# A change to a kernel

A Trainium2 kernel in Tile. Each change is traced through the code before it is run; then its result is given, and at the end why.

## The inputs

From the reference program:

~~~python
kernel_name = 'mk_gnn_preln_d1_gnn_r8_1a4c0d'
_drawn_inputs = setup_inputs
def setup_inputs(seed: int=0):
    np.random.seed(seed)
    _w = jnp.asarray
    def _rec_inputs():
        import jax
        import jax.numpy as jnp
        _gk = jax.random.key(seed)
        x = -0.0005121 + 1.001 * jax.random.normal(jax.random.fold_in(_gk, 1), (6250, 64), jnp.float32)
        _s = jax.random.randint(jax.random.fold_in(_gk, 2), (100000,), 0, 6250, jnp.int32)
        _d = jax.random.randint(jax.random.fold_in(_gk, 3), (100000,), 0, 6250, jnp.int32)
        _loop = jnp.arange(6250, dtype=jnp.int32)
        src = jnp.concatenate([_s, _d, _loop])
        dst = jnp.concatenate([_d, _s, _loop])
        _o = jnp.argsort(dst, stable=True)
        src = src[_o]
        dst = dst[_o]
        edge_attr_64 = -8.16379e-05 + 0.999858 * jax.random.normal(jax.random.fold_in(_gk, 12), (206250, 64), jnp.float32)
        return (x, src, dst, edge_attr_64)
    x, src, dst, edge_attr_64 = _rec_inputs()
    def _L0_gnn_setup():
        import jax, jax.numpy as jnp
        import numpy as np
        N_NODES = 6250
        N_EDGES = 200000
        HID = 64
        key = jax.random.key(seed)
        ks = jax.random.split(key, 8)
        node_feat = jax.random.normal(ks[0], (N_NODES, HID), dtype=jnp.float32)
        edge_feat = jax.random.normal(ks[1], (N_EDGES, HID), dtype=jnp.float32)
        src = jax.random.randint(ks[2], (N_EDGES,), 0, N_NODES, dtype=jnp.int32)
        dst = jax.random.randint(ks[3], (N_EDGES,), 0, N_NODES, dtype=jnp.int32)
        s1 = 1.0 / np.sqrt(HID)
        s2 = 1.0 / np.sqrt(2 * HID)
        W1 = jax.random.uniform(ks[4], (HID, 2 * HID), jnp.float32, -s1, s1)
        b1 = jax.random.uniform(ks[5], (2 * HID,), jnp.float32, -s1, s1)
        W2 = jax.random.uniform(ks[6], (2 * HID, HID), jnp.float32, -s2, s2)
        b2 = jax.random.uniform(ks[7], (HID,), jnp.float32, -s2, s2)
        return {'node_feat': node_feat, 'edge_feat': edge_feat, 'src': src, 'dst': dst, 'W1': W1, 'b1': b1, 'W2': W2, 'b2': b2}
    _L0_gnn_all = _L0_gnn_setup()
    _L0_gnn_in = {k: v for k, v in _L0_gnn_all.items() if k in ('W1', 'b1', 'W2', 'b2')}
    del _L0_gnn_all
    return {'x': x, 'src': src, 'dst': dst, 'edge_attr_64': edge_attr_64, 'L0_gnn_W1': _L0_gnn_in['W1'], 'L0_gnn_b1': _L0_gnn_in['b1'], 'L0_gnn_W2': _L0_gnn_in['W2'], 'L0_gnn_b2': _L0_gnn_in['b2']}
def setup_inputs(seed=0):
    import zlib
    import numpy as np
    out = dict(_drawn_inputs(seed))
    spreads = {}
    factors = {'L0_gnn_b1': 7.07, 'L0_gnn_b2': 3.761}
    for name, (base, spread) in spreads.items():
        noise = np.random.default_rng([zlib.crc32(name.encode()), seed]).standard_normal(out[name].shape)
        drawn = base * np.exp(spread * noise) if base else spread * noise
        out[name] = jnp.asarray(drawn.astype(out[name].dtype))
    for name, factor in factors.items():
        out[name] = (out[name] * factor).astype(out[name].dtype)
    return out
~~~

## The kernel

This version passes the check below. Parts that the changes do not touch are left out, as marked.

~~~python
import struct
from contextlib import ExitStack
import concourse.bass as bass
import concourse.tile as tile
from concourse import mybir
from concourse.bass import ds
from concourse.masks import make_identity
from concourse._compat import with_exitstack
F32 = mybir.dt.float32
BF16 = mybir.dt.bfloat16
I32 = mybir.dt.int32
I16 = mybir.dt.int16
# ... lines 13 to 16 left out
OP = mybir.AluOpType
AX = mybir.AxisListType
PSUM = bass.MemoryType.PSUM
P = 128
N = 6250
E = 206250
D = 64
# ... lines 24 to 26 left out
J = 8
G = -(-E // (P * J))
GN = 256
GB = 2
W = 42
CN = 42
JQ = 4
JP = 3
CT = JQ * JP
# ... lines 36 to 38 left out
WQ = 18
QP = 32
assert WQ <= QP and JQ * QP == 128 and QS[-1] + WQ == CN
# ... lines 42 to 48 stand in the diff
assert (E - (G - 1) * P * J) <= P * JL and J % JL == 0
HI = 49
LO_BITS = 7
DST_BITS = 13
V = 3
SLOTS = 127
# ... lines 55 to 61 stand in the diff
FRESH = 8
SC = ST * V
TURNS = (13, 8, 3)
# ... lines 65 to 67 left out
SECOND = (10, 11, 12, 13, 14, 15, 16)
PART = (0, 0, 12, 12, 24, 24, 36, 36, HI)
CHUNKS = ((9, 9), (11, 11), (13, 13))
# ... lines 71 to 85 stand in the diff
NWIN = TILES - NX
NS = NWIN * V
IC = -(-NWIN // P)
# ... lines 89 to 91 left out
CV = CN // V
assert NC * CN == NS and BN % CN == 0 and CV * V == CN and NX == CV
RC = P // JQ
NT = -(-NC // RC)
L1 = 256
NR = GN * P * J // L1 // P
Q1 = 64
QA = Q1 + P
assert Q1 % 32 == 0 and Q1 + 96 <= GA < QA
# ... lines 101 to 104 left out
WE = 4
MARK = 0x4300
DIGIT_BITS = 0x4200
# ... lines 108 to 121 stand in the diff
OPENING_US = 8.0
def four_bytes(byte):
    return struct.unpack("<f", bytes([byte] * 4))[0]
@with_exitstack
def gnn_kernel(ctx: ExitStack, tc: tile.TileContext, x, src_t, dst_t, dst_g, edge, w1, b1, w2, b2, out):
    nc = tc.nc
    start = [b * BN - (NX * V if b > SB else 0) for b in range(NW)] + [NS]
    while start[-1] < N:
        start.append(min(start[-1] + BN, N))
# ... lines 131 to 135 left out
    def columns_of_block(b):
        return BN if b < NW - 1 else BTL * V
    def block_of(n):
        b = min(n // STEPS, NW - 1)
        return b, n - b * STEPS
    consts = ctx.enter_context(tc.tile_pool(name="consts", bufs=1))
    dram = ctx.enter_context(tc.tile_pool(name="dram", bufs=1, space=bass.MemoryType.DRAM))
    ps = ctx.enter_context(tc.tile_pool(name="ps", bufs=2, space=PSUM))
    work = ctx.enter_context(tc.tile_pool(name="work", bufs=2))
    small = ctx.enter_context(tc.tile_pool(name="small", bufs=1))
    table = dram.tile([HI * P, D], F32, name="table")
    packed = dram.tile([QA * P * J, 1], I32, name="packed")
    packed_1 = dram.tile([(Q1 + 1) * P * J, 1], I32, name="packed_1")
    agg = consts.tile([P, ACOLS], F32, name="sums")
    h2 = consts.tile([P, HI, 2 * D], F32R, name="h2")
    kq = consts.tile([P, 2, R, 2, 2], BF16, name="kq")
    kv = consts.tile([P, R, 2, 2], BF16, name="kv")
    hotb = consts.tile([P, HOTS, HT, (WS + WL) * A8], I32, name="hotb")
    late = ctx.enter_context(tc.tile_pool(name="late", bufs=1))
    pools = [tc.tile_pool(name=n, bufs=1, reuse_waits="tile") for n in ("lists", "other")]
# ... lines 156 to 169 stand in the diff
    nc.gpsimd.memset(xl[:, HI - 1, :], 0.0)
    thirds = [(0, 16), (16, 32), (32, HI)]
    def load_x(k, queue):
        h0, h1 = thirds[k]
        h1 = min(h1, HI - 1)
        queue.dma_start(xl[:, h0:h1, :], x[h0 * P:h1 * P, :].rearrange("(h l) d -> l h d", l=P))
# ... lines 176 to 180 left out
    starts = small.tile([1, NT * RC], F32, name="starts")
    nc.vector.memset(starts, 0.0)
    ones = consts.tile([P, P], F32, name="ones")
# ... lines 184 to 190 stand in the diff
    srcl = pr.tile([P, 2, P, J], I32, name="srcl")
    for part, z in ((srcl[Q1:Q1 + 32, 0], zero[Q1:Q1 + 32]), (srcl[96:, 1], zero[96:])):
        nc.scalar.activation(part.rearrange("q p j -> q (p j)"), z.to_broadcast([32, P * J]), AF.Copy,
                             bias=float(FAR << DST_BITS))
    HW = V * P
    iota_hw = small.tile([P, IC + 1], F32, name="iota_hw")
    nc.gpsimd.iota(iota_hw, pattern=[[HW, IC + 1]], base=0, channel_multiplier=0,
                   allow_small_or_imprecise_dtypes=True)
    iota_v = pr.tile([P, P], F32, name="iota_v")
    nc.gpsimd.iota(iota_v, pattern=[[V, P]], base=-HW, channel_multiplier=0,
                   allow_small_or_imprecise_dtypes=True)
    nfirst = small.tile([P, IC], F32, name="nfirst")
    nc.gpsimd.iota(nfirst, pattern=[[HW, IC]], base=0, channel_multiplier=V,
# ... lines 204 to 208 left out
    iota = consts.tile([P, WR], F32, name="iota")
    nc.gpsimd.iota(iota, pattern=[[1, WR]], base=0, channel_multiplier=0,
# ... lines 211 to 218 left out
    for k, of in enumerate((1.0 - W, 0.5, WQ - 0.5)):
        nc.gpsimd.memset(edge_w[:, k:k + 1], of)
    needed = small.tile([1, GP], F32, name="needed")
    nc.gpsimd.iota(needed, pattern=[[31, GP]], base=NEED_P, channel_multiplier=0,
                   allow_small_or_imprecise_dtypes=True)
    begins_i = pr.tile([P, NC], I32, name="begins_i")
# ... lines 225 to 231 stand in the diff
    iota_q = small.tile([P, CQ], I16, name="iota_q")
    nc.gpsimd.iota(iota_q, pattern=[[CN, CQ]], base=CN - 1, channel_multiplier=0)
    select = consts.tile([P, W], F32, name="select")
    nc.gpsimd.memset(select, 1.0)
    for q in range(JQ):
# ... lines 237 to 241 left out
    below = small.tile([P, P], BF16, name="below")
    nc.gpsimd.affine_select(below, onesb, pattern=[[1, P]], compare_op=OP.is_gt, fill=0.0,
                            base=0, channel_multiplier=-1)
# ... lines 245 to 258 stand in the diff
    less = pr.tile([P, NR, P], BF16, tag="less", name="less")
    nc.vector.tensor_tensor(less, rest.unsqueeze(2).to_broadcast([P, NR, P]),
                            iota_v.unsqueeze(1).to_broadcast([P, NR, P]), op=OP.is_lt)
    pf = ps.tile([P, IC], F32, tag="po", name="pf", bufs=1)
    for c in range(NR):
        nc.tensor.matmul(pf, minus, from_hw[:, c, :IC], start=(c == 0), stop=False)
# ... lines 265 to 273 stand in the diff
    nhalf = small.tile([P, IC], F32, name="nhalf")
    nc.vector.tensor_scalar(nhalf, nfirst, -1.0, 0.5, op0=OP.mult, op1=OP.add)
    inside = small.tile([P, PC + 1], F32, name="inside")
# ... lines 277 to 289 left out
    first_i = small.tile([P, IC], I32, name="first_i")
    rows_of = {}
    def fetch_row(i):
        at = rows_at + i * L1 if i < 11 else squares_at + (i - 11) * L1
        rows_of[i] = agg[:, at:at + L1].bitcast(I32)
        gather(rows_of[i], dst_g.rearrange("q h (r k) -> (q h r) k", k=L1), row_i[:, i:i + 1])
    def seek(i0, n):
        for i in range(i0, i0 + n):
            nc.scalar.activation(agg[:, junk_at:junk_at + L1 // 2].bitcast(BF16), rows_of[i], AF.Sign,
                                 bias=nhalf[:, i:i + 1], accum_out=first[:, i, 1:2])
    def place(i0, n):
        to = first[:, i0:i0 + n, 0]
        nc.vector.scalar_tensor_tensor(to, first[:, i0:i0 + n, 1], -0.5, middle[:, i0:i0 + n],
                                       op0=OP.mult, op1=OP.add)
        nc.vector.tensor_tensor(first_i[:, i0:i0 + n], to, limit[:, i0:i0 + n], op=OP.min)
    rel = consts.tile([P, NT * RC, JQ, JP], BF16, name="rel")
    dst_p = consts.tile([P, GP, J], I32, name="dst_p")
    rel_p = dst_p.bitcast(F32)
    base_i = consts.tile([1, GP], I32, name="base_i")
    row2 = small.tile([P, GP], F32, name="row2")
    starts_i = small.tile([1, NC], I32, name="starts_i")
    cols = small.tile([P, NT + 1], F32, name="cols")
    cols_i = small.tile([P, NT], I32, name="cols_i")
# ... lines 313 to 320 left out
    def chunk_rows(c0, c1):
        px = known.pop(("s", c0))
        s = starts[:, c0:c1]
        nc.vector.tensor_scalar(s, px[:1, :c1 - c0], float(G * P * J - CE), None, op0=OP.min)
        nc.vector.tensor_copy(starts_i[:, c0:c1], s)
    def chunk_quarters(t0, t1):
        n = (t1 - t0) * RC
        assert n <= JP * RC
        quarters = late.tile([P, JP * RC, JQ], F32, tag="dstq", bufs=2, name="quarters")[0:1, :n]
        nc.vector.tensor_tensor(quarters, starts[:, t0 * RC:t1 * RC].unsqueeze(2).to_broadcast([1, n, JQ]),
                                row_e.unsqueeze(1).to_broadcast([1, n, JQ]), op=OP.add)
        known["q", t0] = quarters
    def chunk_columns(t0, t1, tag="po", bufs=1):
        px = ps.tile([P, NT + 1], F32, tag=tag, name="pcols", bufs=bufs)
        quarters = known.pop(("q", t0))
        rows = [(t, quarters[:, (t - t0) * RC:(t - t0 + 1) * RC, :]) for t in range(t0, t1)]
        if t0 == 0:
            rows.append((NT, row_n))
        for t, of in rows:
# ... lines 340 to 388 left out
    def load(u):
        for k in range(GB):
            load_chunk(u, k)
    hot_of = {}
    by_node = {}
# ... lines 394 to 402 left out
        at = (i * GB + c) * D
# ... lines 404 to 412 left out
        by_node[b] = spare["by_node"]
        nc.vector.tensor_copy(by_node[b][:, :n], bank[:, :n])
    def ring_runs(b, a, z):
        if b % 2 == 0:
            return [(a, z, a)]
        own = FRESH * SC
# ... lines 419 to 432 left out
    def tiles_of(g):
        return J if g < G - 1 else JL
    to_add = []
    done_at = [0] * G
    def add_sums():
        for g, pa in to_add:
            done_at[g] = max(made)
            to = agg[:, ds(bases.pop(g), W)]
# ... lines 441 to 448 left out
    def sum_group(g, tiles):
        b = g % GB
        pa = bank[:, 512 - GB * W:].rearrange("p (b w) -> p b w", b=GB)[:, b, :]
        hot = hot_g.pop(g)
# ... lines 453 to 470 left out
    def norm_mean(k):
        h0, h1 = thirds[k]
        nc.vector.tensor_reduce(mean[:, h0:h1], xh[:, h0:h1], AX.X, OP.add)
    def norm_center(k):
        h0, h1 = thirds[k]
        nc.vector.scalar_tensor_tensor(xh[:, h0:h1], wide(mean, h0, h1), -1.0 / D, xh[:, h0:h1], op0=OP.mult, op1=OP.add)
        part = agg[:, squares_at + h0 * D:squares_at + h1 * D].rearrange("p (h d) -> p h d", d=D)
        nc.scalar.activation(part, xh[:, h0:h1], AF.Square)
        squares[k] = part
    def norm_var(k):
        h0, h1 = thirds[k]
        nc.vector.tensor_reduce(var[:, h0:h1], squares.pop(k), AX.X, OP.add)
    def norm_root():
        nc.vector.tensor_scalar(var, var, 1.0 / D, EPS, op0=OP.mult, op1=OP.add)
        nc.scalar.activation(t, var, AF.Sqrt)
    def norm_scale():
# ... lines 487 to 489 left out
        nc.vector.tensor_scalar(t, t, -0.5, 1.5, op0=OP.mult, op1=OP.add)
        nc.vector.tensor_tensor(rs, rs, t, op=OP.mult)
    def norm_h(k):
        h0, h1 = thirds[k]
        nc.vector.scalar_tensor_tensor(xh[:, h0:h1], xh[:, h0:h1], 0.0, wide(rs, h0, h1), op0=OP.max, op1=OP.mult)
        nc.sync.dma_start(table.rearrange("(l h) d -> l h d", l=P)[:, h0:h1, :], xh[:, h0:h1])
    uppers = {}
    def split_upper(k):
        h0, h1 = thirds[k]
        at = squares_at + 4 * L1 + h0 * D
        upper = agg[:, at:at + (h1 - h0) * D].rearrange("p (h d) -> p h d", d=D)
        nc.vector.tensor_scalar(upper.bitcast(I32), xh[:, h0:h1].bitcast(I32), -4096, None, op0=OP.bitwise_and)
        nc.scalar.activation(h2[:, h0:h1, :D], upper, AF.Copy)
        uppers[k] = upper
    def split_lower(k):
        h0, h1 = thirds[k]
        nc.vector.tensor_tensor(h2[:, h0:h1, D:], xh[:, h0:h1], uppers.pop(k), op=OP.subtract)
    def clear(k, n):
        c = start[SB + 1]
        a, z = c + (ACOLS - c) * k // n, c + (ACOLS - c) * (k + 1) // n
        nc.scalar.activation(agg[:, a:z], zero.to_broadcast([P, z - a]), AF.Copy)
# ... lines 511 to 515 left out
    parts = [(0, Q1), (Q1, GA)]
    srcf = src.bitcast(F32)
    pts = {}
    def src_turn(k):
        a, z = parts[k]
        nc.scalar.activation(srcf[:, a * J:z * J], src[:, a * J:z * J], AF.Copy)
# ... lines 522 to 524 left out
    def src_copy(k):
        a, z = parts[k]
        nc.scalar.activation(srcl[:z - a, k], pts[k][:z - a].rearrange("q j p -> q p j"), AF.Copy)
# ... lines 528 to 537 left out
    nc.sync.dma_start(src[:, Q1 * J:], src_t[:, Q1 * J:GA * J])
    nc.sync.dma_start(dstn[:, 1], dst_rows[Q1:QA])
    norm_mean(1)
# ... lines 541 to 547 stand in the diff
    seek(0, 2)
    norm_var(0)
    place(0, 2)
    norm_center(2)
    norm_var(1)
    seek(2, 2)
# ... lines 554 to 556 left out
    seek(4, 3)
    nc.scalar.activation(row2, pe, AF.Copy)
    w1s = consts.tile([P, HID], F32, name="w1s")
    nc.sync.dma_start(w1s[:D, :], w1)
    nc.sync.dma_start(w1s[D:, :], w1)
    w2s = consts.tile([HID, D], F32, name="w2s")
# ... lines 563 to 565 left out
    b2s = consts.tile([NP, D], F32, name="b2s")
    nc.sync.dma_start(b2s, b2.partition_broadcast(NP))
    src_p = consts.tile([P, GP * J], I32, name="src_p")
    nc.sync.dma_start(src_p, src_t[:, GA * J:])
    nc.sync.dma_start(dst_p, dst_t.rearrange("p (g j) -> p g j", j=J)[:, GA:, :])
    for e in range(J // JL):
        part, of = slice(e * P * JL // J, (e + 1) * P * JL // J), slice((G - 1) * J + e * JL, (G - 1) * J + (e + 1) * JL)
        nc.sync.dma_start(src_p[part, (GP - 1) * J:(GP - 1) * J + JL], src_t[:P * JL // J, of])
        nc.sync.dma_start(dst_p[part, GP - 1, :JL], dst_t[:P * JL // J, of])
    src_copy(1)
    def table_rows(index, tmp):
        nc.vector.tensor_scalar(tmp, index, LO_BITS, None, op0=OP.logical_shift_right)
        nc.vector.tensor_scalar(index, index, P - 1, None, op0=OP.bitwise_and)
        nc.vector.scalar_tensor_tensor(index, index, float(HI), tmp, op0=OP.mult, op1=OP.add)
    def find_groups():
        nc.vector.tensor_scalar(base_i, row2[0:1, :], 0.0, float(N - 1), op0=OP.max, op1=OP.min)
        nc.vector.tensor_tensor(rel_p, dst_p, row2.unsqueeze(2).to_broadcast([P, GP, J]), op=OP.subtract)
    words_of = {}
    def fetch_words(i0, n, p, index):
        words_of[i0] = late.tile([P, 2, P], I32, name="words", bufs=2)
# ... lines 586 to 591 left out
    def unpack(i0, n, p, base, checked):
        words = words_of.pop(i0)[:p, :n]
        code = late.tile([P, 3, 2, 2, P], I16, name="code")
        both = code[:p, 0, :, :n]
# ... lines 596 to 602 stand in the diff
            nc.vector.tensor_scalar(both[:, 1], low, LO_BITS, (1 << DST_BITS - LO_BITS) - 1,
                                    op0=OP.logical_shift_right, op1=OP.bitwise_and)
            nc.vector.tensor_scalar(node, words, DST_BITS, None, op0=OP.logical_shift_right)
        def offsets():
            for i in range(n):
                nc.vector.tensor_scalar(near[:, i], node[:, i], base[:, i:i + 1], float(V),
                                        op0=OP.subtract, op1=OP.min)
            nc.vector.tensor_scalar(near, near, -1.0, 1.0, op0=OP.max, op1=OP.add)
        def inside_of():
            nc.vector.tensor_scalar(near, near, V, None, op0=OP.bitwise_and)
            nc.vector.tensor_scalar(other[:checked, :, :SLOTS], near[:checked, :, :SLOTS], 0.0, 0.0, op0=OP.is_gt,
                                    op1=OP.add, accum_out=inside[:checked, at_k:at_k + 1])
# ... lines 615 to 632 left out
    def turn_values(i, p):
        code = unpacked.pop(i)
# ... lines 635 to 638 left out
    def in_ring(cols):
        for a, z, col in cols:
            while a < z:
# ... lines 642 to 644 left out
    def key_copies(i, q, cols):
        pk = turned["k", i] if q == 0 else turned.pop(("k", i))
        for a, n, at in in_ring(cols):
            nc.scalar.activation(
                kq[:, q, at:at + n].rearrange("s i k o -> s (i k) o"),
                pk[:, q, a:a + n].rearrange("s i k -> s (i k)").unsqueeze(2).to_broadcast([P, 2 * n, 2]),
                AF.Copy)
    def value_powers(i, cols):
        pw = turned.pop(("v", i))
        for a, n, at in in_ring(cols):
            nc.scalar.activation(
                kv[:, at:at + n].rearrange("s i k o -> s (i k) o"),
                pw[:, a:a + n].rearrange("s i k -> s (i k)").unsqueeze(2).to_broadcast([P, 2 * n, 2]),
                AF.Copy)
# ... lines 659 to 664 left out
    def unpack_pair(i0):
        n = min(2, IC - i0)
        return unpack(i0, n, P, nfirst[:, i0:i0 + n], min(P, NWIN - i0 * P) if n == 1 else P)
# ... lines 668 to 696 left out
    def second_picks():
        flag, ends, prk = flags["flag"], flags["ends"], flags.pop("rank")
        fl = small.tile([P, 4, IC], F32, name="fl")
        rank, one = fl[:, 0, :], fl[:, 1, :]
        of = fl[:, 2:4, :].rearrange("p a i -> p i a")
        nc.vector.tensor_scalar(of[:, :, 0], nfirst, float(V), None, op0=OP.add)
        nc.vector.tensor_scalar(of[:, :, 1], ends[:, :IC], float(SLOTS), float(EA), op0=OP.add, op1=OP.min)
        nc.vector.tensor_scalar(one, nfirst, float(DUMP), None, op0=OP.subtract)
        nc.vector.scalar_tensor_tensor(rank, prk, 1.0, flag, op0=OP.add, op1=OP.mult)
        pick = late.tile([P, IC, NX], F32, tag="part", name="pick")
        nc.vector.tensor_tensor(pick, rank.unsqueeze(2).to_broadcast([P, IC, NX]),
                                iota[:, 1:NX + 1].unsqueeze(1).to_broadcast([P, IC, NX]), op=OP.is_equal)
        flags["pick"], flags["of"], flags["one"] = pick, of, one
    def second_words():
        pick, of, one = flags["pick"], flags["of"], flags["one"]
        pxn = ps.tile([P, 2 + NX], F32, tag="po", name="pxn", bufs=1)
        px, pn = pxn[:, :2], pxn[:, 2:]
        for i in range(IC):
            nc.tensor.matmul(px[:NX, :], pick[:, i, :], of[:, i, :], start=(i == 0), stop=(i == IC - 1))
# ... lines 716 to 718 left out
    def second_found():
        px, pn = flags.pop("found")
        second_i = small.tile([NX, 1], I32, name="second_i")
        nc.vector.tensor_copy(second_i, px[:NX, 1:2])
        nc.vector.tensor_scalar(second_b, px[:NX, 0:1], float(V), None, op0=OP.subtract)
        nc.vector.tensor_scalar(second_n, pn[:1, :], float(DUMP), float(DUMP), op0=OP.add, op1=OP.min)
        flags["i"] = second_i
    def second_fetch():
        queue.insert(0, (WORDS_US / 2, lambda: fetch_words(2 * PC, 1, NX, [flags.pop("i")[:, :]])))
# ... lines 728 to 731 left out
    def outside(k):
        over = ps.tile([P, 512], F32, tag="po", name="over", bufs=1)[:, :GP * J]
# ... lines 734 to 742 left out
    def limits():
        nc.vector.tensor_reduce(sums_of[:, 0:1], bad[:, :2], AX.X, OP.add)
        nc.vector.tensor_reduce(sums_of[:, 1:2], inside, AX.X, OP.add)
        nc.vector.tensor_reduce(sums_of[:, 2:3], bad[:, 2:], AX.X, OP.add)
# ... lines 747 to 751 left out
    odd_i = small.tile([1, 1], I32, name="odd_i")
    def limits_found():
        pb = known.pop("b")
        nc.vector.tensor_scalar(found[:, 0:1], pb[:1, 0:1], 0.0, None, op0=OP.is_gt)
        nc.vector.tensor_scalar(found[:, 1:2], pb[:1, 1:2], float(EA), None, op0=OP.not_equal)
        nc.vector.tensor_scalar(found[:, 2:3], pb[:1, 2:3], 2.0 * EA, None, op0=OP.not_equal)
# ... lines 758 to 764 stand in the diff
    def encode(k):
        c, n = k * EB % R, min(EB, TILES - k * EB)
        at = work.tile([P, EB, 2, A8], BF16, name="at", bufs=1)
        of = work.tile([P, EB, 2, WE], BF16, name="of", bufs=1)
        for to, iota_k, m, key in ((at, iota_a, A8, kq[:, 0]), (of, iota_w, WE, kq[:, 1])):
            nc.vector.tensor_tensor(
                to[:, :n].rearrange("s i k (m o) -> s (i k) m o", o=2),
# ... lines 772 to 774 left out
        pairs_of = of[:, :n].rearrange("s i k (m o) -> s (i k) m o", o=2)
        nc.vector.tensor_tensor(pairs_of, pairs_of, kv[:, c:c + n].rearrange("s i k o -> s (i k) o").unsqueeze(2)
                                .to_broadcast([P, 2 * n, WE // 2, 2]), op=OP.mult)
        codes[k] = at, of
    def rows_of_tiles(j):
        if j * HT >= TILES:
            return
        at, of = codes[j * HT // EB]
        o, n = j * HT % EB, min(HT, TILES - j * HT)
        hot = hotb[:, j % HOTS]
        for k, c, m in ((0, 0, WS), (1, WS * A8, WL)):
            nc.vector.tensor_tensor(
                hot[:SLOTS, :n, c:c + m * A8].rearrange("s i (w a) -> s i w a", a=A8),
                at[:SLOTS, o:o + n, k].unsqueeze(2).to_broadcast([SLOTS, n, m, A8]),
                of[:SLOTS, o:o + n, k, :m].unsqueeze(3).to_broadcast([SLOTS, n, m, A8]), op=OP.mult)
        hots[j] = hot.bitcast(F8)
    def count(n):
        t0 = (n - 1) * ST
        m = min(PAIR, TILES - t0)
        pc = ps.tile([P, 1024], F32, tag="pc", name="pc")
        for j in range(m):
            hot = hots[(t0 + j) // HT][:, (t0 + j) % HT]
            nc.tensor.matmul(pc[:, j * WPC:j * WPC + HI], hot[:, :P], hot[:, P:P + HI], start=True, stop=True)
        b, s = block_of(n - 1)
        own = HI - (BY_VECTOR if n == NSTEP - 1 else 0)
        of = pc.bitcast(U8).rearrange("p (m h k) -> p h m k", h=WPC, k=4)
# ... lines 801 to 807 stand in the diff
        if a == 0:
            pvs[b] = ps.tile([P, 512], F32, tag="pv", name="pv")[:, :columns_of_block(b)]
        c = ring_from(b)
        for h in range(a, z):
            nc.tensor.matmul(pvs[b], h2[:, h, :], ring[:, h, c:c + columns_of_block(b)], start=(h == 0), stop=(h == HI - 1))
    after = consts.tile([P, HI * D], F32, tag="x", name="after")
    XB = 4
    spare = {}
    at = [0]
    def cut(n):
        at[0] += n
        assert at[0] <= HI * D
        return after[:, at[0] - n:at[0]]
    kept = [(b, min(b + XB, NW), b // XB % 2) for b in range(0, NW, XB)] + [(NW, NB, 2)]
    xs = [cut(n * 2 * D)[:NP].rearrange("p (b k d) -> p b k d", b=n, k=2) for n in (XB, XB, NB - NW)]
# ... lines 823 to 825 left out
    spare["by_node"] = cut(BN // CN * D)
    tail = cut(NX * V)
    hids.append(spare["by_node"][:, :BN])
    hots_p = [cut(J * W) for _ in range(GB)]
    hids.append(hots_p[0][:, :BN])
    spare["hotp"] = [a.rearrange("p (j w) -> p j w", j=J) for a in hots_p]
    SECONDS = [(SB + 1) * STEPS + FRESH + 1 + 4 * k for k in range(-(-NX // 2))]
    def add_products(b):
        pv = pvs.pop(b)
        n = nodes(b)
        for a, z, c in at_columns(b, 0, n):
            to = agg[:, start[b] + a:start[b] + z]
            if b <= SB:
                nc.vector.tensor_copy(to, pv[:, c:c + z - a])
            else:
                nc.vector.tensor_tensor(to, to, pv[:, c:c + z - a], op=OP.add)
        if b == SB:
            for a, z, c in at_columns(b, n, n + NX * V):
                nc.vector.tensor_copy(tail[:, a - n:z - n], pv[:, c:c + z - a])
    def add_seconds(k):
        n = min(2, NX - k)
        node = nc.values_load_multi_w_load_instructions(
            second_n[0:1, k:k + n], engines=[mybir.EngineType.DVE], min_val=0, max_val=DUMP,
            skip_runtime_bounds_check_because="sums of a node's number and 0, at most DUMP by a min")[1]
        for j in range(n):
            to = agg[:, ds(node[j], V)]
            nc.vector.tensor_tensor(to, to, tail[:, (k + j) * V:(k + j + 1) * V], op=OP.add)
    def residual(g):
        b0, b1, slot = kept[g]
        assert all(b in stored for k in range(g) if kept[k][2] == slot for b in range(*kept[k][:2]))
        b = b0
        while b < b1:
            z = b + 1
            while z < b1 and pairs[z] == pairs[b]:
                z += 1
            to = xs[slot][:, b - b0:z - b0]
            if pairs[b] < NP:
                nc.vector.memset(to[pairs[b] // 64 * 64:], 0.0)
            nc.sync.dma_start(to[:pairs[b]], x[start[b]:start[z], :].rearrange("(b p k) d -> p b k d", p=pairs[b], k=2))
            b = z
    def add_b2(g):
        b0, b1, slot = kept[g]
        n = 2 * (b1 - b0)
        biased.update(range(b0, b1))
        to = xs[slot][:, :b1 - b0].rearrange("p b k d -> p (b k) d")
        nc.vector.tensor_tensor(to, to, b2s.unsqueeze(1).to_broadcast([NP, n, D]), op=OP.add)
# ... lines 872 to 874 left out
    def mlp_hidden(b, k=0):
        n = start[b + 1] - start[b]
        made[b >= NW] = start[b + 1]
# ... lines 878 to 881 left out
    def mlp_product(b, k=0):
        hid = outs[b]
        po = ps.tile([P, 2, D], F32, tag="pc" if k else "po", name="po", bufs=2 if k else 1)
# ... lines 885 to 887 left out
    def mlp_add(b):
        assert b in biased
        y = xs_of[b][:pairs[b]]
        nc.vector.tensor_tensor(y, outs.pop(b)[:pairs[b]], y, op=OP.add)
    def mlp_store(b):
# ... lines 893 to 898 stand in the diff
        rows = edge[g * P * J:g * P * J + P * n, :].rearrange("(p e j) d -> e p (j d)", e=J // n, j=n)
        for e in range(J // n):
            nc.sync.dma_start(parts_of[g][e * P * n // J:(e + 1) * P * n // J, :n].rearrange("p j d -> p (j d)"),
                              rows[e])
# ... lines 903 to 913 stand in the diff
        while queue and pool[0] <= us:
# ... lines 915 to 925 stand in the diff
    for i in range(7, IC):
        fetch_row(i)
    norm_scale()
    for f in unpack_pair(0):
        f()
    turn(0, P, columns(0))
    place(2, 5)
# ... lines 933 to 937 left out
    chunk_starts(0, 2 * RC, "pc", 2)
    encode(0)
    rows_of_tiles(0)
    chunk_rows(0, 2 * RC)
    chunk_quarters(0, 2)
    chunk_columns(0, 2, "pc", 2)
    seek(7, 4)
    pools[0].__exit__(None, None, None)
    ring = ctx.enter_context(pools[1]).tile([P, HI, (STEPS + FRESH) * SC], F32R, name="ring")
    def first_loads():
# ... lines 948 to 962 stand in the diff
        87: [lambda: chunk_starts(2 * RC, NC)],
        89: [lambda: chunk_rows(2 * RC, NC)],
        90: [lambda: chunk_quarters(2, NT)],
# ... lines 966 to 973 stand in the diff
    for n in range(2 * RP):
        before.setdefault(106 + 14 * n, []).append(lambda n=n: inside_rel(n))
    for k in range(3):
        before.setdefault(SPLITS[k], []).append(lambda k=k: split_upper(k))
        before.setdefault(SPLITS[k] + 1, []).append(lambda k=k: split_lower(k))
    for n, f in zip(SECOND, (second_ends, second_flags, second_ranks, second_picks, second_words, second_found, second_fetch)):
        before.setdefault(n, []).append(f)
    def deadline(c):
        return c // EB * EB // ST - EB // ST + AHEAD - 1
    turns = {}
    tops = {}
    def encoded(n):
        return ((n - AHEAD) * ST // EB + 2) * EB
    def unpack_later(n, f):
        fs = []
        before.setdefault(n, []).append(lambda: fs.extend(f()))
        for k in range(4):
            before.setdefault(n + k, []).append(lambda k=k: fs[k]())
    def turn_later(n, i, p, cols):
        for k, f in TURN:
            (turns if f in "kv" else tops).setdefault(n + k, []).append(
                {"k": lambda: turn_keys(i, p), "v": lambda: turn_values(i, p), "0": lambda: key_copies(i, 0, cols),
                 "1": lambda: key_copies(i, 1, cols), "p": lambda: value_powers(i, cols)}[f])
    for i in range(1, IC):
        c0, c1 = columns(i)[0][2], columns(i)[-1][2] + columns(i)[-1][1] - columns(i)[-1][0]
# ... lines 999 to 1007 stand in the diff
    assert n + TURN[-1][0] <= deadline(SX)
    unpack_later(n - 4, lambda: unpack(2 * PC, 1, NX, second_b, NX))
    turn_later(n, 2 * PC, NX, [(0, NX, SX)])
    for t in range(1, NT):
        n = 78 + 14 * t
        before.setdefault(n, []).append(lambda t=t: t > 1 and queue.insert(0, (GATHER_US, lambda: fetch_dst(t))))
        n = 33 if t == 1 else 87 + 14 * t
        before.setdefault(n, []).append(lambda t=t: chunk_nodes(t))
        before.setdefault(n + 2 + (t > 1), []).append(lambda t=t: chunk_turn(t))
    def clock(n):
        return n * HEAD_US if n < STEPS else STEPS * HEAD_US + (n - STEPS) * STEP_US
    for g in range(len(kept)):
        n = 40 + 4 * g if g < 2 else 94 if kept[g][2] == 2 else XB * g * STEPS + 10
        before.setdefault(n, []).append(lambda g=g: residual(g))
        before.setdefault(min(n + 12, NSTEP - 1), []).append(lambda g=g: add_b2(g))
# ... lines 1023 to 1025 left out
    def at_step(step, f, *a):
        later.setdefault(step, []).append(lambda: f(*a))
    def mlp(m, n, late):
        for k, f in zip((0, late, late + 1, late + 2), (mlp_hidden, mlp_product, mlp_add, mlp_store)):
            at_step(n + k, f, m)
# ... lines 1031 to 1037 stand in the diff
        if b < NW - 1:
# ... lines 1039 to 1045 stand in the diff
            add_sums()
            for m in range(NW + 1, NB):
                if (start[m + 1] + 30) * (E / N) <= upto * P * J and m not in queued:
                    queued.add(m)
                    ready.append(m)
        at_step(n, f)
    assert len(PART) == FRESH + 1
    for n in range(NSTEP):
        b, s = block_of(n)
        for f in tops.get(n, []) + before.get(n, []):
# ... lines 1056 to 1058 left out
        if n % (HT // ST) == 0:
            rows_of_tiles(n // (HT // ST) + 1)
        if n % (EB // ST) == AHEAD and n // (EB // ST) * EB + EB < TILES:
            encode(n // (EB // ST) + 1)
        if b and 1 <= s < FRESH:
            products(b - 1, PART[s], PART[s + 1])
        if b and s == FRESH:
            add_products(b - 1)
            if b - 1 > SB:
                ready.append(b - 1)
# ... lines 1069 to 1072 left out
                ready[:0] = range(SB + 1)
        if s in LAYERS and ready:
            mlp(ready.pop(0), n, LAYERS[s])
# ... lines 1076 to 1082 stand in the diff
                add_later(n + 5)
            if n == 3:
                pool[0] = clock(n - 1) + OPENING_US
            pool_until(clock(n) + LAND_US)
    pool_until(2 * NSTEP * STEP_US)
    for n in sorted(later):
        for f in later[n]:
            f()
    add_sums()
    b = NW - 1
    take_sums(b)
    ends = [m for m in range(NW + 1, NB) if m not in queued and
            (start[m + 1] + 30) * (E / N) <= h_next * P * J] + ready
    queued.update(ends)
    pieces = [lambda: [chunk_place(u) for u in of_block[b]]]
    ends = sorted(ends + [m for m in range(NW, NB) if m not in queued])
    queued.update(ends)
# ... lines 1100 to 1110 stand in the diff
    assert all(m < NW for m in ends[:early])
    for m in ends[:early]:
        pieces += layers_of(0, m)
    pieces += [lambda g=g: last_group(g) for g in rest]
    pieces.append(add_sums)
# ... lines 1116 to 1127 left out
    for g in range(GA, G):
        assert done_at[g] <= 31 * (g - GA) + NEED_P, (g, done_at[g], 31 * (g - GA) + NEED_P)
    order.__exit__(None, None, None)
    odd = nc.values_load(odd_i, min_val=0, max_val=4)
    with tc.If(odd > 0):
        nc.vector.memset(agg, 0.0)
        firsts_of = hotb[:, 0].rearrange("p i w -> p (i w)")[:, :G].bitcast(F32)
        bases_of = hotb[0:1, 1].rearrange("p i w -> p (i w)")[:, :G]
        top = small.tile([P, 2, 2], F32, name="top")
        dst4 = [work.tile([P, P * J // 2], I32, tag="feat", bufs=FEATS, name="dst4") for _ in range(4)]
        for k in range(4):
            nc.sync.dma_start(dst4[k], dst_g[:, k // 2, k % 2 * (P * J // 2):(k % 2 + 1) * (P * J // 2)])
        wides = [work.tile([1, G], dt, tag="hotf", name="wides") for dt in (F32, I32)]
        for which in (OP.min, OP.max):
# ... lines 1142 to 1144 left out
            diag2 = work.tile([P, P, 2], F32, tag="pfeat", bufs=ROWS, name="diag2")
# ... lines 1146 to 1149 left out
            if which == OP.min:
                nc.vector.tensor_copy(firsts_of, pe2[:, :G])
                nc.vector.tensor_scalar(bases_of, firsts_of[0:1, :], 0.0, float(N - 1), op0=OP.max, op1=OP.min)
        nc.vector.tensor_tensor(wides[0], pe2[0:1, :G], firsts_of[0:1, :], op=OP.subtract)
        nc.vector.tensor_scalar(wides[1], wides[0], float(WR), None, op0=OP.add)
        nc.vector.tensor_scalar(wides[1], wides[1], WR_BITS, None, op0=OP.arith_shift_right)
        with tc.For_i(0, G, 1) as g:
            feat = work.tile([P, J, D], F32, tag="pfeat", bufs=ROWS, name="feat2")
            hsrc = work.tile([P, J, D], F32, tag="pfeat", bufs=ROWS, name="hsrc")
            nc.sync.dma_start(feat.rearrange("p j d -> p (j d)"),
                              edge.rearrange("(g p j) d -> g p (j d)", p=P, j=J)[ds(g, 1), :, :]
                              .rearrange("o p f -> (o p) f"))
            index = work.tile([P, J], I32, name="index", bufs=1)
            nc.sync.dma_start(index, src_t[:, ds(g * J, J)])
            index_hi = work.tile([P, J], I32, name="index_hi", bufs=1)
            table_rows(index, index_hi)
            dst_1 = work.tile([P, J], I32, name="dst_1", bufs=1)
            nc.sync.dma_start(dst_1, dst_t[:, ds(g * J, J)])
            left = work.tile([P, J], F32, name="left", bufs=1)
            nc.vector.tensor_tensor(left, dst_1, firsts_of[:, ds(g, 1)].to_broadcast([P, J]), op=OP.subtract)
            for j in range(J):
                gather(hsrc[:, j, :], table[:, :], index[:, j:j + 1])
            first_n = nc.values_load(bases_of[0:1, ds(g, 1)], engines=[mybir.EngineType.DVE],
                                     min_val=0, max_val=N - 1)
            more = nc.values_load(wides[1][0:1, ds(g, 1)], min_val=0, max_val=N // WR + 1)
            with tc.For_i(0, more, 1) as w:
                hot = work.tile([P, J, WR], F32, tag="pfeat", bufs=ROWS, name="hotr")
                nc.vector.tensor_tensor(hot, left.unsqueeze(2).to_broadcast([P, J, WR]),
                                        iota.unsqueeze(1).to_broadcast([P, J, WR]), op=OP.is_equal)
                nc.vector.tensor_scalar(left, left, float(WR), None, op0=OP.subtract)
                pr2 = ps.tile([D, WR], F32, tag="po", name="pr2", bufs=1)
                for j in range(J):
                    nc.tensor.matmul(pr2, feat[:, j, :], hot[:, j, :], start=(j == 0), stop=False)
                    nc.tensor.matmul(pr2, hsrc[:, j, :], hot[:, j, :], start=False, stop=(j == J - 1))
                at_n = nc.s_assert_within(first_n + w * WR, 0, N + W - 1)
                nc.vector.tensor_tensor(agg[:D, ds(at_n, WR)], agg[:D, ds(at_n, WR)], pr2, op=OP.add)
# ... lines 1186 to 1192 left out
def kernel(x, src, dst, edge_attr_64, L0_gnn_W1, L0_gnn_b1, L0_gnn_W2, L0_gnn_b2):
# ... lines 1194 to 1197 left out
    src_t = np.full(G * P * J, N, src.dtype)
# ... lines 1199 to 1201 left out
    edge_p = np.zeros((G * P * J, D), edge.dtype)
    edge_p[:E] = edge
    def by_tiles(a):
        return np.ascontiguousarray(a[:G * P * J].reshape(G, P, J).transpose(1, 0, 2).reshape(P, G * J))
# ... lines 1206 to 1217 left out
    args = [nc.dram_tensor(f"in_{k}", a.shape, mybir.dt.from_np(a.dtype), kind="ExternalInput").ap()
            for k, a in arrays.items()]
    args.append(nc.dram_tensor("out_y", (N, D), F32, kind="ExternalOutput").ap())
# ... lines 1221 to 1224 left out
~~~

## The check

Each version is built for the chip and then run in the instruction-level simulator with its race detector on. The run must end, and the outputs must be finite and agree with the reference within bounds. A version can fail by a data race, a semaphore race, a deadlock, NaN or inf, wrong values, a read of memory that it has not written, or a refusal by the build. The simulator fills memory that was never written with NaN and refuses most reads of bytes that still belong to an earlier tile. Tile gives a tile its slot at its first write; tiles of one tag take their slots in the order in which the code first writes them, while other ready work may be reordered; a deadlock over slots is found when the kernel is built.

## Change 1, to the kernel above

~~~diff
--- before.py
+++ after.py
@@ -42,7 +42,7 @@
 WR = 64
 WR_BITS = 6
 ACOLS = N + W + WR
-GP = 20
+GP = 30
 GA = G - GP
 EA = GA * P * J
 JL = 4
@@ -55,7 +55,7 @@
 NX = 14
 BT = 84
 BN = V * BT
-NW = 23
+NW = 22
 SB = 3
 ST = 6
 STEPS = BT // ST
@@ -71,15 +71,16 @@
 FEATS = 6
 FIRST_CHUNKS = ((13, 13), (14, 14), (14, 14))
 FIRST_HOT_AT = (11, 12, 14)
-LAST_CHUNKS = ((5, 5), (9, 9))
+LAST_CHUNKS = ((4, 4), (6, 6))
 HOT_AT = (3, 6, 10)
+LAST_HOT_AT = (2, 4)
 TAKE = 0
 PLACE = 3
 GROUPS = (1, 3)
 LAST_GROUPS = (1, 5)
 LAYERS = {11: 2, 5: 2}
 BY_VECTOR = 24
-BTL = 56
+BTL = 42
 PAIR = 2 * ST
 WPC = 64
 TILES = (NW - 1) * BT + BTL
@@ -108,14 +109,14 @@
 ONE = 0x3c
 TOP = 0x60
 HOTS = 3
-ROWS = 3
+ROWS = 2
 EB = 36
 HT = 18
 R = 7 * EB
 assert EB % HT == 0 and HT % ST == 0 and 32 * WS == P and 32 * WL >= HI and STEPS % 2 == 0 and FRESH % 2 == 0
 HEAD_US = 1.7
 STEP_US = 1.04
-GATHER_US = 2.0
+GATHER_US = 1.3
 WORDS_US = 1.7
 LAND_US = 4.0
 NEED_P = N - 31 * GP - 6
@@ -156,14 +157,14 @@
     pr = pools[0].__enter__()
     order = tc.manual_schedule()
     order.__enter__()
-    firsts_i = small.tile([P, NR], I32, name="firsts_i")
+    firsts_i = pr.tile([P, NR], I32, name="firsts_i")
     nc.sync.dma_start(firsts_i.unsqueeze(2), dst_g.rearrange("q h (r k) -> q (h r) k", k=L1)[:, :, 0:1])
     src = pr.tile([P, GA * J], I32, name="src")
     dstn = pr.tile([P, 2, P * J], I32, name="dstn")
     dst_rows = dst_g.rearrange("q h k -> (q h) k")
     nc.scalar.dma_start(src[:, :Q1 * J], src_t[:, :Q1 * J])
     nc.sync.dma_start(dstn[:Q1 + 1, 0], dst_rows[:Q1 + 1])
-    firstp_i = small.tile([1, GP + GA % 2], I32, name="firstp_i")
+    firstp_i = pr.tile([1, GP + GA % 2], I32, name="firstp_i")
     nc.scalar.dma_start(firstp_i.rearrange("o (q h k) -> o q h k", h=2, k=1),
                         dst_g[GA // 2:G // 2, :, 0:1].unsqueeze(0))
     xl = consts.tile([P, HI, D], F32, tag="x", name="xl")
@@ -184,7 +185,7 @@
     nc.vector.memset(ones, 1.0)
     onesb = small.tile([P, P], BF16, name="onesb")
     nc.vector.memset(onesb, 1.0)
-    minus = small.tile([P, P], BF16, name="minus")
+    minus = pr.tile([P, P], BF16, name="minus")
     nc.vector.memset(minus, -1.0)
     root = small.tile([P, 1], F32, name="root")
     nc.scalar.activation(root, zero, AF.Sqrt)
@@ -225,7 +226,7 @@
     nc.gpsimd.iota(begins_i, pattern=[[CV, NC]], base=P, channel_multiplier=-1)
     row_e = small.tile([1, JQ], F32, name="row_e")
     nc.gpsimd.iota(row_e, pattern=[[CQ, JQ]], base=0, channel_multiplier=0, allow_small_or_imprecise_dtypes=True)
-    row_n = small.tile([1, RC, JQ], F32, name="row_n")
+    row_n = pr.tile([1, RC, JQ], F32, name="row_n")
     for q in range(JQ):
         nc.gpsimd.iota(row_n[:, :, q], pattern=[[CN, RC]], base=QS[q], channel_multiplier=0,
                        allow_small_or_imprecise_dtypes=True)
@@ -245,14 +246,14 @@
     squares_at, rows_at, junk_at = 0, HI * D, ACOLS - L1 // 2
     stat_at = rows_at + 11 * L1
     assert stat_at + 4 * HI <= junk_at
-    firsts = small.tile([P, NR], F32, name="firsts")
+    firsts = pr.tile([P, NR], F32, name="firsts")
     nc.vector.tensor_copy(firsts, firsts_i)
     from_hw = pr.tile([P, NR, IC + 1], BF16, name="from_hw")
     nc.vector.tensor_tensor(from_hw, firsts.unsqueeze(2).to_broadcast([P, NR, IC + 1]),
                             iota_hw.unsqueeze(1).to_broadcast([P, NR, IC + 1]), op=OP.is_ge)
-    n_hw = small.tile([P, NR], F32, name="n_hw")
+    n_hw = pr.tile([P, NR], F32, name="n_hw")
     nc.vector.tensor_reduce(n_hw, from_hw, AX.X, OP.add)
-    rest = small.tile([P, NR], F32, name="rest")
+    rest = pr.tile([P, NR], F32, name="rest")
     nc.vector.scalar_tensor_tensor(rest, n_hw, -float(HW), firsts, op0=OP.mult, op1=OP.add)
     in_hw = pr.tile([P, NR, IC], BF16, name="in_hw")
     nc.vector.tensor_tensor(in_hw, from_hw[:, :, :IC], from_hw[:, :, 1:], op=OP.subtract)
@@ -265,9 +266,9 @@
         nc.tensor.matmul(pf, less[:, c, :], in_hw[:, c, :], start=False, stop=(c == NR - 1))
     bank = ps.tile([P, 512], F32, name="bank", bufs=1)
     nc.vector.memset(bank, 0.0)
-    row = small.tile([P, IC], F32, name="row")
+    row = pr.tile([P, IC], F32, name="row")
     nc.vector.tensor_scalar(row, pf, float(P * NR - 1), 0.0, op0=OP.add, op1=OP.max)
-    row_i = small.tile([P, IC], I32, name="row_i")
+    row_i = pr.tile([P, IC], I32, name="row_i")
     nc.vector.tensor_copy(row_i, row)
     middle = small.tile([P, IC], F32, name="middle")
     nc.vector.tensor_scalar(middle, row, float(L1), float(L1 // 2), op0=OP.mult, op1=OP.add)
@@ -541,7 +542,7 @@
     norm_center(0)
     norm_center(1)
     norm_mean(2)
-    firstp = small.tile([1, GP], F32, name="firstp")
+    firstp = pr.tile([1, GP], F32, name="firstp")
     nc.vector.tensor_copy(firstp, firstp_i[:, GA % 2:])
     pe = ps.tile([P, GP], F32, tag="po", name="pe", bufs=1)
     nc.tensor.matmul(pe, ones[0:1, :], firstp, start=True, stop=True)
@@ -596,7 +597,7 @@
         low = words.bitcast(I16).rearrange("p i (s o) -> p i s o", o=2)[..., 0]
         node = late.tile([P, 2, P], I32, name="node")[:p, :n]
         near = late.tile([P, 2, P], I16, name="near")[:p, :n]
-        other = late.tile([P, 2, P], I16, name="other")[:p, :n]
+        other = node.bitcast(I16)
         at_k = (i0 + 1) // 2
         def fields():
             nc.vector.tensor_scalar(both[:, 0], low, P - 1, None, op0=OP.bitwise_and)
@@ -758,7 +759,7 @@
         nc.vector.tensor_reduce(found[:, 4:5], found[:, :4], AX.X, OP.add)
         nc.vector.tensor_copy(odd_i, found[:, 4:5])
     made = [0, 0]
-    NSTEP = -(-TILES // ST)
+    NSTEP = -(-TILES // PAIR) * 2
     codes = {}
     hots = {}
     AHEAD = 2
@@ -801,7 +802,9 @@
         for u, v, c in ring_runs(b, s * SC, s * SC + m * V):
             to = ring[:, :, c:c + v - u].rearrange("p h (m k) -> p h m k", k=V)
             u, v = u // V - s * ST, v // V - s * ST
-            nc.scalar.activation(to[:, :own], of[:, :own, u:v, :V], AF.Copy)
+            cuts = [0, PART[3], own] if s == STEPS - 2 else [0, own]
+            for h0, h1 in zip(cuts, cuts[1:]):
+                nc.scalar.activation(to[:, h0:h1], of[:, h0:h1, u:v, :V], AF.Copy)
             if own < HI:
                 nc.vector.tensor_copy(to[:, own:], of[:, own:HI, u:v, :V])
     def products(b, a, z):
@@ -893,6 +896,7 @@
         stored.add(b)
         nc.sync.dma_start(out[start[b]:start[b + 1], :].rearrange("(p k) d -> p k d", k=2), xs_of[b][:pairs[b]])
     parts_of = {}
+    rows_of_h = {}
     def load_h(g):
         parts_of[g] = work.tile([P, J, D], F32, name="pfeat", bufs=ROWS)
         n = tiles_of(g)
@@ -903,11 +907,12 @@
     queue = []
     pool = [0.0]
     def fetch_h(g):
-        if g not in parts_of:
-            load_h(g)
+        if g >= G:
+            return
+        rows_of_h[g] = work.tile([P, J, D], F32, name="hrows", bufs=ROWS)
         for j in range(tiles_of(g)):
             queue.append((GATHER_US, lambda j=j: gather(
-                parts_of[g][:, j, :], table[:, :], src_p[:, (g - GA) * J + j:(g - GA) * J + j + 1], OP.add)))
+                rows_of_h[g][:, j, :], table[:, :], src_p[:, (g - GA) * J + j:(g - GA) * J + j + 1])))
         queue.append((0.0, lambda: fetched.setdefault(g, pool[0])))
     fetched = {}
     def pool_until(us):
@@ -915,11 +920,16 @@
             cost, f = queue.pop(0)
             pool[0] += cost
             f()
+    def add_rows(g):
+        n = tiles_of(g)
+        to = parts_of[g][:, :n]
+        nc.vector.tensor_tensor(to, to, rows_of_h.pop(g)[:, :n], op=OP.add)
+        fetch_h(g + ROWS)
     def features_h(g):
         read_bases(g, 1)
         sum_group(g, parts_of.pop(g))
         if g + ROWS < G:
-            fetch_h(g + ROWS)
+            load_h(g + ROWS)
     fetch_pair(0)
     for g in range(GA, GA + 2):
         load_h(g)
@@ -948,15 +958,13 @@
         src_hi = late.tile([P, GP * J], I32, tag="part", name="src_hi")
         table_rows(src_p, src_hi)
         load(0)
-        for g in range(GA + 2, GA + ROWS):
-            load_h(g)
     before = {
         1: [lambda: norm_h(0), lambda: chunk_index(0, 2), lambda: fetch_dst(0), lambda: fetch_dst(1)],
         2: [lambda: norm_h(1), lambda: norm_h(2), lambda: [fetch_h(g) for g in range(GA, GA + ROWS)]],
         3: [first_loads, lambda: seek(11, 2)],
         4: [lambda: load(1)],
-        5: [lambda: seek(13, 2), lambda: load(2)],
-        6: [lambda: place(7, 8)],
+        5: [lambda: seek(13, IC - 13), lambda: load(2)],
+        6: [lambda: place(7, IC - 7)],
         8: [lambda: chunk_nodes(0)],
         9: [lambda: chunk_turn(0)],
         16: [find_groups],
@@ -966,8 +974,8 @@
         93: [lambda: chunk_columns(2, NT)],
         95: [lambda: chunk_index(2, NT)],
         100: [lambda: outside(0), lambda: outside(1)],
-        (NW - 1) * STEPS + 8: [limits],
-        (NW - 1) * STEPS + 9: [limits_found],
+        (NW - 1) * STEPS + 4: [limits],
+        (NW - 1) * STEPS + 6: [limits_found],
     }
     for k, n in enumerate(CLEARS):
         before.setdefault(n, []).append(lambda k=k: clear(k, len(CLEARS)))
@@ -999,9 +1007,10 @@
         n = min((n for n in range(deadline(c0) + 1 - TURN[-1][0]) if n % STEPS in (TURNS if i > 2 else (2,)) and c1 - R <= encoded(n)),
                 key=lambda n: (i > 2 and TURNS.index(n % STEPS), -n))
         if i > 1 and i % 2 == 0:
-            before.setdefault(max(n - 20, 3), []).append(lambda i=i: i > 2 and queue.insert(
+            k = 9 if i > 2 else 4
+            before.setdefault(max(n - k - 16, 3), []).append(lambda i=i: i > 2 and queue.insert(
                 0, (WORDS_US * 2, lambda: fetch_pair(i))))
-            unpack_later(n - 4, lambda i=i: unpack_pair(i))
+            unpack_later(n - k, lambda i=i: unpack_pair(i))
         assert n <= (NW - 1) * STEPS + 7
         turn_later(n, i, P, columns(i))
     n = 23
@@ -1031,7 +1040,7 @@
     for b in range(NW):
         n = b * STEPS
         for u, at_c, at_h in zip(of_block[b], FIRST_CHUNKS if b == 0 else CHUNKS if b < NW - 1 else LAST_CHUNKS,
-                                 HOT_AT if b else FIRST_HOT_AT):
+                                 FIRST_HOT_AT if b == 0 else HOT_AT if b < NW - 1 else LAST_HOT_AT):
             at_step(n + at_h, chunk_hot, u)
             for c in range(units[u][2]):
                 at_step(n + at_c[c], chunk_sum, u, c)
@@ -1039,7 +1048,7 @@
             at_step(n + STEPS + TAKE, take_sums, b)
             for u in of_block[b]:
                 at_step(n + STEPS + PLACE, chunk_place, u)
-    h_next = GA
+    h_next = added = GA
     def add_later(n):
         upto = h_next
         def f():
@@ -1076,7 +1085,10 @@
         for f in later.pop(n, []) + turns.pop(n, []):
             f()
         if n >= 3:
-            if s in (GROUPS if b < NW - 1 else LAST_GROUPS) and h_next < G and fetched.get(h_next, 1e9) + LAND_US <= clock(n + 2):
+            if added in parts_of and fetched.get(added, 1e9) + LAND_US <= clock(n):
+                add_rows(added)
+                added += 1
+            if s in (GROUPS if b < NW - 1 else LAST_GROUPS) and h_next < added:
                 group_hot(h_next)
                 at_step(n + 2, features_h, h_next)
                 h_next += 1
@@ -1100,11 +1112,17 @@
     rest = range(h_next, G)
     for g in rest[:GB]:
         group_hot(g)
+    for g in range(added, min(h_next + ROWS, G)):
+        add_rows(g)
+        pool_until(1e9)
     def last_group(g):
         add_sums()
         if g >= h_next + GB:
             group_hot(g)
         features_h(g)
+        if g + ROWS < G:
+            add_rows(g + ROWS)
+            pool_until(1e9)
     def layers_of(k, m):
         return [lambda: mlp_hidden(m, k % 3), lambda: mlp_product(m, k % 3), lambda: [mlp_add(m), mlp_store(m)]]
     early = len([m for m in ends if m < NW])
~~~

### Trace

1. The diff, in order.
 - Constants: GP 20 to 30, NW 23 to 22, BTL 56 to 42, ROWS 3 to 2, GATHER_US 2.0 to 1.3, and new LAST_CHUNKS and LAST_HOT_AT.
 - Pools: firsts_i, firstp_i, minus, row_n, firsts, n_hw, rest, row, row_i and firstp go from `small` to `pr`, the "lists" pool.
 - `other` becomes `node.bitcast(I16)`.
 - NSTEP is rounded up to a pair.
 - The ScalarE copy from the count PSUM tile into the ring is cut at PART[3] for s == STEPS - 2.
 - `fetch_h` gathers into new tiles of tag "hrows" (bufs=ROWS) without OP.add. `add_rows` adds them on VectorE. `features_h` now loads instead of fetching.
 - `first_loads` drops one load loop. Seek and place counts follow IC. The limits steps, unpack lead times, hot times and group loop change, and the tail gains add_rows calls.

2. Shapes. G = ceil(206250/1024) = 202, so GA = 172 (was 182) and EA = 176128. The assert asks Q1+96 = 160 <= 172 < QA = 192, which holds. TILES = 21*84+42 = 1806, NWIN = 1792, IC = 14 exactly, NS = 5376 and CV = 14 = NX. NS/42 = 128, so NT is 4 if NC follows that quotient, as the assert requires. The printed asserts hold.

3. Do the windows cover the edges before EA? Node 5376 begins near edge 33*5376 = 177408. That is 1280 past EA, with a spread near 155, so they do. NEED_P = 6250-930-6 = 5314, while group 172 starts near node 176128/33 = 5337, the same 23-node margin as before (5624 against 5647). No fault here.

4. Last steps. NSTEP = ceil(1806/12)*2 = 302. The last count is at n = 301: t0 = 1800, m = min(12, 6) = 6, hot list 1800//18 = 100. `rows_of_tiles(100)` runs at n = 297. It needs codes[50], made by `encode(50)` at n = 296 (296 % 6 == 2, and 49*36+36 = 1800 < 1806). With 301 steps the final count would be missing, so the rounding is what supplies it. `own` is cut by BY_VECTOR at n = 301 = NSTEP-1. Closed.

5. Ring copy cut: [0, PART[3], own] = [0, 12, own] with own >= 25. The ranges 0..12 and 12..own are disjoint and together the same as before, in fp32/ring form from the same PSUM view on the same engine. Closed.

6. Tiles moved to `pr`. Are they read after `pools[0].__exit__`? firsts, n_hw, rest and minus serve the pf matmuls. row and row_i serve the row gathers, whose last printed issue is `fetch_row(i)` for i in 7..13, before the exit. firstp is read by the pe matmul, also before it. row_n is read only at t0 == 0, in `chunk_columns(0, 2, "pc", 2)`, before the exit. The ring reuses those bytes under tracked waits. Closed.

7. `other` as a view of node: `offsets` reads node first, and `inside_of` then writes other[:checked, :, :SLOTS]. An int16 view has 256 elements in its last dimension and 127 are used, so shapes agree. Whether lines 615 to 632 read node or other again is left out.

8. The new rows pipeline. fetch_h(172) and fetch_h(173) take both hrows slots. `add_rows(172)` reads the first and then calls fetch_h(174), whose gather waits for that add. load_h(174) comes after sum_group(172) releases its pfeat slot. Middle, g = 185: the add needs parts_of[185], loaded by features_h(183), and `if added in parts_of` guards it. Last: fetch_h(202) returns at `g >= G`, and load_h is guarded by g+ROWS < G. The rows of group 201 are tiles_of = 4 in both the gather and the add. In the tail, `pool_until(2 * NSTEP * STEP_US)` drains queued gathers before the tail add_rows, and each later add_rows is followed by pool_until(1e9). Both operands are SBUF fp32 on VectorE, at the same start partition. Two slots suffice for the main path.

9. Who else uses tag "pfeat" with bufs=ROWS? The code under `tc.If(odd > 0)` does: diag2, then feat2, hsrc and hotr. Does the fallback fit two slots? diag2 is finished before the loop. In the loop over g:
 - `feat = work.tile(... tag="pfeat", bufs=ROWS, name="feat2")` is first written by the edge DMA: slot one.
 - `hsrc = work.tile(... tag="pfeat", bufs=ROWS, name="hsrc")` is first written by the first gather: slot two.
 - `hot = work.tile(... tag="pfeat", bufs=ROWS, name="hotr")` is first written by the is_equal tensor_tensor in the inner loop: it needs a third slot.

10. Could feat or hsrc be released before hot is written? The inner loop issues `nc.tensor.matmul(pr2, feat[:, j, :], hot[:, j, :] ...)` and `nc.tensor.matmul(pr2, hsrc[:, j, :], hot[:, j, :] ...)`. Each reads feat or hsrc together with hot. The release of feat depends on these matmuls, the matmuls on hot's data, and hot's write on a release of feat or hsrc. With ROWS = 3 hot took the third slot; with ROWS = 2 the ring of dependences closes.

11. Does a false branch avoid it? `odd` is a runtime value and the body is traced and scheduled whatever it will be. The slot allocation for the If body and both For_i bodies happens when the kernel is built. The new "hrows" tag gives its slots to no pfeat tile, and no changed line renames feat2, hsrc or hotr. `order.__exit__` comes earlier, but a free scheduler cannot write hot before it has a slot, nor run the matmuls before hot.

12. Remaining places. `after` holds (4+4+4)*128 + 384 + 42 + 672 = 2634 of 3136 columns from printed cuts; the remaining cuts are left out. `seek(13, 1)` and `place(7, 7)` match IC = 14. The limits come at steps 298 and 300, below NSTEP.

13. Weighing. The reordered edge pipeline and moved tiles close on the printed lines. The three simultaneously live pfeat tiles in the fallback against two slots are certain on every schedule and arise at build time, before any run. The forecast is a slot deadlock found by the build. An unseen assert is a smaller possibility.

Verdict before the run: it deadlocks (chance of passing: 4 in 100).

### Result

The version deadlocked.

~~~text
DeadlockException: Deadlock detected!
Tile hotr_8706 (needed by I-8707, InstTensorTensor from kernel.py::1195) is waiting for a slot of tag 'pfeat' of pool 'work' (bufs=2); all of that tag's slots are held by feat2_8633, hsrc_8634.
If the tiles on a line above must be live at the same time, raise bufs= for their tag or give some of them another tag.
  line 1239, in kernel: with tile.TileContext(nc) as tc:
~~~

## Trying a fix

Steps 9 to 11 found it: `hotr_8706` is the third live "pfeat" tile, and `feat2_8633` and `hsrc_8634` hold both slots (bufs=2). The fallback needs one more slot; the new tag "hrows", same shape and idle by then, lends it without more SBUF.

~~~diff
--- before.py
+++ after.py
@@ -1174,5 +1174,5 @@
         with tc.For_i(0, G, 1) as g:
             feat = work.tile([P, J, D], F32, tag="pfeat", bufs=ROWS, name="feat2")
-            hsrc = work.tile([P, J, D], F32, tag="pfeat", bufs=ROWS, name="hsrc")
+            hsrc = work.tile([P, J, D], F32, tag="hrows", bufs=ROWS, name="hsrc")
             nc.sync.dma_start(feat.rearrange("p j d -> p (j d)"),
                               edge.rearrange("(g p j) d -> g p (j d)", p=P, j=J)[ds(g, 1), :, :]
~~~

The fallback then holds `feat2` and `hotr` in the two slots of "pfeat" and `hsrc` in one of "hrows", whose earlier tiles are released by `add_rows` before the If. Tags and sizes stay, so the space total does too. The message shows that tracing got past the printed `done_at` asserts. The risk left is a fault of the main path that only the run shows, such as the `other` view over left-out lines. Chance of passing: 88 in 100.

The patched version produced NaN or inf.

~~~text
output 0 (6250, 64): relative error nan (under 2e-2 is asked for); farthest at (4998, 0): nan for -0.834047794342041; 16128 of 400000 elements are not finite
~~~

### A second try, on top of the first

The first fault is gone: the build passed, and another that it hid shows. The 16128 non-finite elements are 252 rows of 64, one BN, and the row 4998 is 20*252-42, `start[20]`. Block 20 is added and put in `ready` only at `s == FRESH`, which is 8, in block 21. The change's NW = 22 and BTL = 42 give NSTEP = 302 and a last block from step 294 to 301, so s ends at 7; the old 318 steps reached 9. `products` covers rows 0 to HI by s = 7, yet `add_products(20)` and `ready.append(20)` never run, so rows 4998 to 5249 likely stay unwritten. The repair must run both after the last products; doing so at the last step when FRESH is not reached keeps the shorter block.

~~~diff
--- before.py
+++ after.py
@@ -1072,5 +1072,5 @@
         if b and 1 <= s < FRESH:
             products(b - 1, PART[s], PART[s + 1])
-        if b and s == FRESH:
+        if b and s == min(FRESH, NSTEP - 1 - b * STEPS):
             add_products(b - 1)
             if b - 1 > SB:
~~~

For blocks 1 to 20 the minimum stays 8; for block 21 it is 7. There `products(20, 36, 49)` closes the accumulation just before `add_products(20)`, and `ready` then carries 20 into `ends`, whose early part runs its layers. Its `add_b2` falls at step 301, and 5250 in `made` is below the 5314 of NEED_P. The risks are an assert or count in the left-out tail and wrong finite values that the NaN hid; the chance stays high. Chance of passing: 85 in 100.

The patched version passed the check.

The run confirms both hunks together: the build orders the fallback and rows 4998 to 5249 come out within bounds. The patch cures both faults and gives up nothing of the change; no order beyond the needed is added. No run shows `odd > 0`, so the fallback's values stay untested, and the patched version was not run on a chip. That `add_products(20)` has no call in the left-out tail was inferred there, and the runs agree.

## Why change 1 failed

Two rules decide the case.

Tiles of one tag that must be live together may not outnumber its slots; the message and the stated check give this rule. The starting kernel took the same three fallback tiles, protected by `ROWS = 3`. A false `odd` at run time does not help, since the body is scheduled at build. The repair keeps `ROWS = 2` and takes one tile from another tag, which breaks the cycle itself.

The second rule: work hung on an exact step of a block happens only if that block has the step. The condition `s == FRESH` finishes the block before, and the code has no other printed place that does so for block 20. A last block of `BTL = 56` had steps 0 to 9 and so held step 8; `BTL = 42`, with `NSTEP` rounded up to a pair, gives steps 0 to 7. An output that no DMA writes reads as NaN in the simulator, which fits one whole block of rows. The patched condition takes the last step where step 8 is missing, after the last `products` call.

On a chip. The build stops while the instructions are being ordered, so no program exists and nothing reaches a chip.

The trace in hindsight. The forecast of a slot deadlock was right, decided by steps 9 and 10. The trace missed the second fault: step 4 checked the final count and the rounding of NSTEP but not `s == FRESH`, so its "Closed" holds for the count alone, and step 13 was too narrow in leaving only "An unseen assert" as another possibility. The claim in step 9 that `diag2` is finished before the loop rests on left-out lines, though the message does not list it as a holder. Left-out lines also stand behind NC in step 2, the call of the final count in step 4, later uses of `node` in step 7 and the remaining cuts in step 12. The passing run of the patched version bears out the new edge pipeline of step 8 and the GP of 30.

To carry over. When a shared `bufs` constant is lowered, count for every tag that uses it, rarely taken fallback branches included, how many tiles must be live together at any one point. When a last block is shortened, check that each step number tested for equality still occurs in it.
